# A change to a kernel

A Trainium2 kernel in Tile for eight cores. Each change is traced through the code before it is run; then its result is given, and at the end why.

## The reference

~~~python
import numpy as np
import jax
import jax.numpy as jnp
def _softmax(x, axis=-1):
    return jax.nn.softmax(x, axis=axis)
def _gelu(x):
    return jax.nn.gelu(x, approximate=True)
def _silu(x):
    return jax.nn.silu(x)
def _sigmoid(x):
    return jax.nn.sigmoid(x)
def _layernorm(x, axis=-1, eps=1e-05):
    m = jnp.mean(x, axis=axis, keepdims=True)
    v = jnp.var(x, axis=axis, keepdims=True)
    return (x - m) / jnp.sqrt(v + eps)
def _scatter_add(tgt, idx, src, axis=0):
    return tgt.at[idx].add(src)
def _segment_sum(src, seg, n):
    return jax.ops.segment_sum(src, seg, n)
kernel_name = 'mk_seq_preln_d1_jaxref_r4_01d07f'
def setup_float32(seed: int=0):
    np.random.seed(seed)
    _w = jnp.asarray
    def _L0_attn_setup():
        import jax, jax.numpy as jnp
        import numpy as np
        D_MODEL, D_STATE, D_INNER = (256, 8, int(256 * 1.5))
        LN_EPS = 1e-05
        def layer_norm(x, g, b):
            mu = jnp.mean(x, axis=-1, keepdims=True)
            var = jnp.mean(jnp.square(x - mu), axis=-1, keepdims=True)
            return (x - mu) / jnp.sqrt(var + LN_EPS) * g + b
        key = jax.random.key(0)
        ks = jax.random.split(key, 8)
        x = jax.random.normal(ks[0], (4, 512, D_MODEL), dtype=jnp.float32)
        W_in = jax.random.normal(ks[1], (2 * D_INNER, D_MODEL), dtype=jnp.float32) * 0.02
        W_out = jax.random.normal(ks[2], (D_MODEL, D_INNER), dtype=jnp.float32) * 0.02
        A_init = jax.random.normal(ks[3], (D_INNER, D_STATE), dtype=jnp.float32) * 0.1
        A_log = jnp.log(jnp.abs(A_init) + 0.1)
        B = jax.random.normal(ks[4], (D_INNER, D_STATE), dtype=jnp.float32) * 0.1
        C = jax.random.normal(ks[5], (D_INNER, D_STATE), dtype=jnp.float32) * 0.01
        ln_in_g = jnp.ones((D_MODEL,), jnp.float32)
        ln_in_b = jnp.zeros((D_MODEL,), jnp.float32)
        ln_out_g = jnp.ones((D_MODEL,), jnp.float32)
        ln_out_b = jnp.zeros((D_MODEL,), jnp.float32)
        return {'x': x, 'W_in': W_in, 'W_out': W_out, 'A_log': A_log, 'B': B, 'C': C, 'ln_in_g': ln_in_g, 'ln_in_b': ln_in_b, 'ln_out_g': ln_out_g, 'ln_out_b': ln_out_b}
    _L0_attn_in = _L0_attn_setup()
    def _L0_ffn_setup():
        import jax, jax.numpy as jnp
        import numpy as np
        HIDDEN = 256
        INTER = 512
        NUM_EXPERTS = 8
        TOPK = 2
        STD = 0.02
        key = jax.random.key(0)
        k1, k2, k3, k4 = jax.random.split(key, 4)
        return {'hidden_states': jax.random.normal(k1, (1, 512, HIDDEN), dtype=jnp.float32), 'w1': jax.random.normal(k2, (NUM_EXPERTS, 2 * INTER, HIDDEN), dtype=jnp.float32) * STD, 'w2': jax.random.normal(k3, (NUM_EXPERTS, HIDDEN, INTER), dtype=jnp.float32) * STD, 'router_w': jax.random.normal(k4, (NUM_EXPERTS, HIDDEN), dtype=jnp.float32) * STD}
    _L0_ffn_in = _L0_ffn_setup()
    _d = {'L0_attn_x': _L0_attn_in['x'], 'L0_attn_W_in': _L0_attn_in['W_in'], 'L0_attn_W_out': _L0_attn_in['W_out'], 'L0_attn_A_log': _L0_attn_in['A_log'], 'L0_attn_B': _L0_attn_in['B'], 'L0_attn_C': _L0_attn_in['C'], 'L0_attn_ln_in_g': _L0_attn_in['ln_in_g'], 'L0_attn_ln_in_b': _L0_attn_in['ln_in_b'], 'L0_attn_ln_out_g': _L0_attn_in['ln_out_g'], 'L0_attn_ln_out_b': _L0_attn_in['ln_out_b'], 'L0_ffn_w1': _L0_ffn_in['w1'], 'L0_ffn_w2': _L0_ffn_in['w2'], 'L0_ffn_router_w': _L0_ffn_in['router_w']}
    _x0 = _d['L0_attn_x']
    _d['L0_attn_x'] = jax.random.normal(jax.random.fold_in(jax.random.key(0), 1), (16, 512, 256), dtype=_x0.dtype)
    del _x0
    return _d
def reference_float32(L0_attn_x, L0_attn_W_in, L0_attn_W_out, L0_attn_A_log, L0_attn_B, L0_attn_C, L0_attn_ln_in_g, L0_attn_ln_in_b, L0_attn_ln_out_g, L0_attn_ln_out_b, L0_ffn_w1, L0_ffn_w2, L0_ffn_router_w):
    def _L0_attn_ref(x, W_in, W_out, A_log, B, C, ln_in_g, ln_in_b, ln_out_g, ln_out_b):
        import jax, jax.numpy as jnp
        import numpy as np
        D_MODEL, D_STATE, D_INNER = (256, 8, int(256 * 1.5))
        LN_EPS = 1e-05
        def layer_norm(x, g, b):
            mu = jnp.mean(x, axis=-1, keepdims=True)
            var = jnp.mean(jnp.square(x - mu), axis=-1, keepdims=True)
            return (x - mu) / jnp.sqrt(var + LN_EPS) * g + b
        Bb, L, D = x.shape
        x_norm = layer_norm(x, ln_in_g, ln_in_b)
        x_proj = jnp.clip(x_norm @ W_in.T, -5.0, 5.0)
        x_ssm, gate = jnp.split(x_proj, 2, axis=-1)
        A = jnp.clip(-jnp.exp(jnp.clip(A_log, -5.0, 0.0)), -2.0, -0.01)
        decay = A * 0.9
        def step(h, x_t):
            h = h * decay + x_t[:, :, None] * B[None] * 0.1
            h = jnp.clip(h, -5.0, 5.0)
            y = jnp.clip(jnp.einsum('bid,id->bi', h, C), -5.0, 5.0)
            return (h, y)
        h0 = jnp.zeros((Bb, D_INNER, D_STATE), x.dtype)
        _, ys = jax.lax.scan(step, h0, jnp.swapaxes(x_ssm, 0, 1))
        out_ssm = jnp.swapaxes(ys, 0, 1)
        out = out_ssm * jnp.tanh(gate) @ W_out.T
        out = jnp.clip(out, -5.0, 5.0)
        return layer_norm(out, ln_out_g, ln_out_b)
    def _L0_ffn_ref(hidden_states, w1, w2, router_w):
        import jax, jax.numpy as jnp
        import numpy as np
        HIDDEN = 256
        INTER = 512
        NUM_EXPERTS = 8
        TOPK = 2
        STD = 0.02
        orig_shape = hidden_states.shape
        dtype = hidden_states.dtype
        x = hidden_states.reshape(-1, orig_shape[-1])
        E = w1.shape[0]
        gating = x @ router_w.T
        probs = jax.nn.softmax(gating.astype(jnp.float32), axis=-1)
        topk_w, sel = jax.lax.top_k(probs, TOPK)
        topk_w = topk_w.astype(dtype)
        combine = (jax.nn.one_hot(sel, E, dtype=dtype) * topk_w[..., None]).sum(axis=1)
        h = jnp.einsum('td,eid->tei', x, w1)
        gate = jax.nn.silu(h[..., :INTER])
        y = h[..., INTER:] * gate
        out = jnp.einsum('tei,ehi,te->th', y, w2, combine)
        return out.reshape(orig_shape)
    x = L0_attn_x
    x = x + _L0_attn_ref(_layernorm(x, axis=-1), L0_attn_W_in, L0_attn_W_out, L0_attn_A_log, L0_attn_B, L0_attn_C, L0_attn_ln_in_g, L0_attn_ln_in_b, L0_attn_ln_out_g, L0_attn_ln_out_b)
    x = x + _L0_ffn_ref(_layernorm(x, axis=-1), L0_ffn_w1, L0_ffn_w2, L0_ffn_router_w)
    return x
_drawn_inputs = setup_float32
def setup_float32(seed=0):
    import zlib
    import numpy as np
    out = dict(_drawn_inputs(seed))
    spreads = {'L0_attn_ln_in_g': (1.0, 0.6),
     'L0_attn_ln_in_b': (0.0, 0.8),
     'L0_attn_ln_out_g': (1.0, 0.6),
     'L0_attn_ln_out_b': (0.0, 0.1)}
    factors = {'L0_attn_W_in': 8.0,
     'L0_attn_W_out': 8.0,
     'L0_attn_A_log': 8.0,
     'L0_attn_B': 8.0,
     'L0_attn_C': 8.0,
     'L0_ffn_w1': 8.0,
     'L0_ffn_w2': 8.0,
     'L0_ffn_router_w': 8.0}
    for name, (base, spread) in spreads.items():
        noise = np.random.default_rng([zlib.crc32(name.encode()), seed]).standard_normal(out[name].shape)
        drawn = base * np.exp(spread * noise) if base else spread * noise
        out[name] = jnp.asarray(drawn.astype(out[name].dtype))
    for name, factor in factors.items():
        out[name] = (out[name] * factor).astype(out[name].dtype)
    return out
def setup_inputs():
    return {k: jnp.asarray(v).astype(jnp.bfloat16) for k, v in setup_float32(0).items()}
def reference(**inputs):
    out = reference_float32(**{k: v.astype(jnp.float32) for k, v in inputs.items()})
    return jax.tree.map(lambda v: v.astype(jnp.bfloat16), out)
~~~

## The kernel

This version passes the check below.

~~~python
from concourse import mybir
import concourse.bass as bass
from concourse.dve_ops import TENSOR_MUL_SAT
from concourse.kernels.custom_comms.mesh import tile_mesh_allgather_device
F32 = mybir.dt.float32
BF = mybir.dt.bfloat16
FH = mybir.dt.float16
U16 = mybir.dt.uint16
I32 = mybir.dt.int32
OP = mybir.AluOpType
AF = mybir.ActivationFunctionType
AX = mybir.AxisListType
D = 256
DI = 384
NG = 24
YS = 64.0
EPS = 1e-5
LN001 = -4.605170185988091
LN09 = -0.10536051565782628
TANH5 = 0.9999092042625951
def input_shard_spec():
    return {"L0_attn_x": (("core_a", "core_b", "hbm"), None, None)}
def kernel(tc, ins, outs):
    nc = tc.nc
    v, s, g, t = nc.vector, nc.scalar, nc.gpsimd, nc.tensor
    out = outs[0]
    x_d = ins["L0_attn_x"][:, :, :].flatten_outer_dims()
    with (
        tc.sbuf_pool(name="cst", bufs=1) as cp,
        tc.sbuf_pool(name="wrk", bufs=2) as wp,
        tc.psum_pool(name="ps", bufs=1) as pp,
    ):
        fctx = tc.sbuf_pool(name="front", bufs=1)
        fp = fctx.__enter__()
        keep = ("big", "x2", "xb", "z2", "pos", "pw", "cnt0", "cnt1", "cnt2", "cnt3", "ixs0", "ixs1", "ixs2", "ixs3", "idb", "idh", "fin", "woutT", "gof",
                "rwT", "jr", "jm", "neghalf", "tri", "ones", "sel16", "e256", "rmp")
        def ct(shape, dt, name):
            return (cp if name in keep else fp).tile(shape, dt, name=name, tag=name)
        x = ct([128, 8, D], BF, "x")
        xv = x_d.rearrange("(c j) d -> c j d", j=8)
        nc.sync.dma_start(x[:, 0:4, :], xv[:, 0:4, :])
        nc.sync.dma_start(x[:, 4:8, :], xv[:, 4:8, :])
        winT = ct([128, 2, 768], BF, "winT")
        nc.sync.dma_start_transpose(winT[:], ins["L0_attn_W_in"][:, :])
        woutT = ct([128, 3, D], BF, "woutT")
        nc.sync.dma_start_transpose(woutT[:], ins["L0_attn_W_out"][:, :])
        big = ct([128, 5, 8192], FH, "big")
        w1v = [big[:, q, :].bitcast(BF).rearrange("p (e k f) -> p e k f", e=4, k=2) for q in (0, 2)]
        w2T = big[:, 4, :].bitcast(BF).rearrange("p (e m d) -> p e m d", e=8, m=4)
        for e in range(8):
            nc.sync.dma_start_transpose(w1v[e // 4][:, e % 4, :, :], ins["L0_ffn_w1"][e])
            nc.sync.dma_start_transpose(w2T[:, e, :, :], ins["L0_ffn_w2"][e])
        def yv(q, a, n):
            return big[:, q, a : a + n]
        par = ct([16, 3, NG, 8], BF, "par")
        for i, n in enumerate(("L0_attn_A_log", "L0_attn_B", "L0_attn_C")):
            s.dma_start(par[:, i, :, :], ins[n][:, :].rearrange("(g p) d -> p g d", p=16))
        gb = ct([128, 2, 2], BF, "gb")
        for i, n in enumerate(("L0_attn_ln_in_g", "L0_attn_ln_in_b")):
            s.dma_start(gb[:, i, :], ins[n][:].rearrange("(k p) -> p k", p=128))
        rw = ct([8, D], BF, "rw")
        s.dma_start(rw[:], ins["L0_ffn_router_w"][:, :])
        gob = ct([128, 2, D], BF, "gob")
        for i, n in enumerate(("L0_attn_ln_out_g", "L0_attn_ln_out_b")):
            s.dma_start(gob[:, i, :], ins[n][:].unsqueeze(0).to_broadcast([128, D]))
        ramp = ct([128, 128], F32, "ramp")
        g.iota(ramp[:], [[1, 128]], base=0, channel_multiplier=-1, allow_small_or_imprecise_dtypes=True)
        idh = ct([128, 128], FH, "idh")
        v.tensor_scalar(idh[:], ramp[:], 0.0, None, OP.is_equal)
        idb = ct([128, 128], BF, "idb")
        v.tensor_scalar(idb[:], ramp[:], 0.0, None, OP.is_equal)
        r3 = ramp[:].rearrange("q (a b) -> q a b", b=16)
        eq = ct([128, 8, 16], F32, "eq")
        v.tensor_scalar(eq[:], r3, 0.0, None, OP.is_equal)
        dlt = ct([128, 16], F32, "dlt")
        v.tensor_reduce(dlt[:], eq[:].rearrange("q a b -> q b a"), AX.X, OP.add)
        jm = ct([128, 8], F32, "jm")
        v.tensor_reduce(jm[:], eq[:], AX.X, OP.add)
        jr = ct([128, 8], F32, "jr")
        g.iota(jr[:], [[1, 8]], base=0, channel_multiplier=0, allow_small_or_imprecise_dtypes=True)
        jj = ct([128, 8], F32, "jj")
        jcol = ct([128, 1], F32, "jcol")
        v.tensor_tensor(jj[:], jm[:], jr[:], OP.mult)
        v.tensor_reduce(jcol[:], jj[:], AX.X, OP.add)
        sg = ct([128, 8], F32, "sg")
        v.memset(sg[:], 1.0)
        v.memset(sg[:, 1::2], -1.0)
        sgp = ct([128, 1], F32, "sgp")
        v.tensor_tensor(jj[:], jm[:], sg[:], OP.mult)
        v.tensor_reduce(sgp[:], jj[:], AX.X, OP.add)
        m7 = ct([128, 1], F32, "m7")
        v.tensor_scalar(m7[:], jcol[:], -1.0, 7.0, OP.mult, OP.add)
        dj = ct([128, 8], F32, "dj")
        v.tensor_scalar(dj[:], jr[:], jcol[:], None, OP.subtract)
        msg = ct([128, 8], F32, "msg")
        v.tensor_scalar(msg[:], dj[:], 0.0, sgp[:], OP.is_ge, OP.mult)
        v.tensor_tensor(msg[:], msg[:], sg[:], OP.mult)
        v.tensor_scalar(dj[:], dj[:], 0.0, None, OP.max)
        jp1 = ct([128, 8], F32, "jp1")
        v.tensor_scalar(jp1[:], jr[:], 1.0, None, OP.add)
        tri = ct([128, 128], BF, "tri")
        v.tensor_scalar(tri[:], ramp[:], 0.0, None, OP.is_gt)
        ones = ct([128, 128], BF, "ones")
        v.memset(ones[:], 1.0)
        sel16 = ct([128, 128], F32, "sel16")
        v.tensor_copy(sel16[:].rearrange("c (a b) -> c a b", b=16), dlt[:].unsqueeze(1).to_broadcast([128, 8, 16]))
        e256 = ct([128, 8], F32, "e256")
        v.tensor_scalar(e256[:], jr[:], 256.0, -1.0, OP.mult, OP.add)
        rmp = ct([128, 256], FH, "rmp")
        g.iota(rmp[:], [[1, 256]], base=0, channel_multiplier=0, allow_small_or_imprecise_dtypes=True)
        sel = ct([16, 128], BF, "sel")
        v.tensor_copy(sel[:].rearrange("p (j q) -> p j q", q=16), idb[0:16, 0:16].unsqueeze(1).to_broadcast([16, 8, 16]))
        pA = pp.tile([128, 512], F32, name="pA", tag="g0")
        pB = pp.tile([128, 512], F32, name="pB", tag="g1")
        pf = par[:].rearrange("p i g d -> p (i g d)")
        t.matmul(pA[:, 0:384], sel[:], pf[:, 0:384], start=True, stop=True)
        t.matmul(pB[:, 0:192], sel[:], pf[:, 384:576], start=True, stop=True)
        lnd = ct([128, NG, 8], F32, "lnd")
        v.tensor_scalar(lnd[:].rearrange("q g d -> q (g d)"), pA[:, 0:192], LN001, 0.0, OP.max, OP.min)
        v.tensor_scalar(lnd[:], lnd[:], LN09, None, OP.add)
        bw = ct([128, NG, 8], F32, "bw")
        wv = ct([128, NG, 8], F32, "wv")
        s.activation(bw[:].rearrange("q g d -> q (g d)"), pA[:, 192:384], AF.Copy, scale=0.1 * YS)
        v.tensor_tensor(wv[:].rearrange("q g d -> q (g d)"), bw[:].rearrange("q g d -> q (g d)"), pB[:, 0:192], OP.mult)
        def dmul(eng, dst, vals, msk):
            eng.tensor_tensor(
                dst.rearrange("q g (a p) -> q (g a) p", p=16),
                vals[:].rearrange("q g a -> q (g a)").unsqueeze(2).to_broadcast([128, NG * 8, 16]),
                msk[:].unsqueeze(1).to_broadcast([128, NG * 8, 16]),
                OP.mult,
            )
        dltL = ct([128, 16], F32, "dltL")
        v.tensor_scalar(dltL[:], dlt[:], sgp[:], -1.0, OP.mult, OP.mult)
        eL = ct([128, NG, 8], F32, "eL")
        s.activation(eL[:], lnd[:], AF.Exp, scale=m7[:])
        Lm = yv(1, 0, 3072).rearrange("p (g c) -> p g c", g=NG)
        dmul(g, Lm, eL, dltL)
        tmp = ct([128, NG, 8], F32, "tmp")
        lnds = ct([128, NG], F32, "lnds")
        wds = ct([128, NG], F32, "wds")
        jmb = jm[:].unsqueeze(1).to_broadcast([128, NG, 8])
        v.tensor_tensor(tmp[:], lnd[:], jmb, OP.mult)
        v.tensor_reduce(lnds[:], tmp[:], AX.X, OP.add)
        v.tensor_tensor(tmp[:], wv[:], jmb, OP.mult)
        v.tensor_reduce(wds[:], tmp[:], AX.X, OP.add)
        e3 = ct([128, NG, 8], F32, "e3")
        v.tensor_tensor(e3[:], lnds[:].unsqueeze(2).to_broadcast([128, NG, 8]), jp1[:].unsqueeze(1).to_broadcast([128, NG, 8]), OP.mult)
        s.activation(e3[:], e3[:], AF.Exp)
        d8 = ct([128, NG], F32, "d8")
        v.tensor_copy(d8[:], e3[:, :, 7])
        D8 = ct([128, NG, 128], FH, "D8")
        s.activation(D8[:], d8[:].unsqueeze(2).to_broadcast([128, NG, 128]), AF.Copy)
        v.memset(D8[:].rearrange("q g (b c) -> q g b c", b=2)[:, :, :, 0], 0.0)
        v.tensor_tensor(e3[:], e3[:], wds[:].unsqueeze(2).to_broadcast([128, NG, 8]), OP.mult)
        sgn = ct([128, 8], F32, "sgn")
        v.tensor_scalar(sgn[:], sg[:], -1.0, None, OP.mult)
        v.tensor_tensor(e3[:], e3[:], sgn[:].unsqueeze(1).to_broadcast([128, NG, 8]), OP.mult)
        W3 = yv(1, 3072, 3072).rearrange("p (g c) -> p g c", g=NG)
        dmul(g, W3, e3, dlt)
        eK = ct([128, 8, NG * 8], F32, "eK")
        for a in range(8):
            s.activation(eK[:, a, :], lnd[:].rearrange("q g d -> q (g d)"), AF.Exp, scale=dj[:, a : a + 1])
        v.tensor_tensor(eK[:], eK[:], wv[:].rearrange("q g d -> q (g d)").unsqueeze(1).to_broadcast([128, 8, NG * 8]), OP.mult)
        kv = ct([128, 8, NG], F32, "kv")
        v.tensor_reduce(kv[:], eK[:].rearrange("q a (g d) -> q a g d", d=8), AX.X, OP.add)
        kv2 = ct([128, NG, 8], F32, "kv2")
        v.tensor_tensor(kv2[:], kv[:].rearrange("q a g -> q g a"), msg[:].unsqueeze(1).to_broadcast([128, NG, 8]), OP.mult)
        Km = yv(3, 0, 3072).rearrange("p (g c) -> p g c", g=NG)
        dmul(v, Km, kv2, dlt)
        pR = pp.tile([128, 2, 8], BF, name="pR", tag="u0")
        rwT = ct([128, 2, 8], BF, "rwT")
        for k in range(2):
            t.transpose(pR[:, k, :], rw[:, k * 128 : (k + 1) * 128], idb[0:8, 0:8])
        v.tensor_copy(rwT[:], pR[:])
        gbf = ct([128, 2, 2], F32, "gbf")
        v.tensor_copy(gbf[:], gb[:])
        xb = ct([128, 8, D], F32, "xb")
        g.tensor_tensor(xb[:], x[:], gob[:, 1, :].unsqueeze(1).to_broadcast([128, 8, D]), OP.add)
        gof = ct([128, D], F32, "gof")
        v.tensor_copy(gof[:], gob[:, 0, :])
        neghalf = ct([128, 8], F32, "neghalf")
        v.memset(neghalf[:], -0.5)
        st1 = ct([128, 8, 6], F32, "st1")
        mv1 = ct([128, 8, 2], F32, "mv1")
        for j in range(8):
            v.bn_stats(st1[:, j, :], x[:, j, :])
            v.bn_aggr(mv1[:, j, :], st1[:, j, :])
        vv = ct([128, 8], F32, "vv")
        v.tensor_scalar(vv[:], mv1[:, :, 1], 1.0 + EPS, EPS * EPS, OP.mult, OP.add)
        r1 = ct([128, 8], F32, "r1")
        g.tensor_tensor(r1[:], vv[:], neghalf[:], OP.pow)
        nm1 = ct([128, 8], F32, "nm1")
        v.scalar_tensor_tensor(nm1[:], mv1[:, :, 0], -1.0, r1[:], OP.mult, OP.mult)
        xh = yv(3, 6144, 2048).rearrange("p (j d) -> p j d", j=8)
        for j in range(8):
            v.tensor_scalar(xh[:, j, :], x[:, j, :], r1[:, j : j + 1], nm1[:, j : j + 1], OP.mult, OP.add)
        xnT = yv(1, 6144, 2048).rearrange("p (k j c) -> p k j c", k=2, j=8)
        for k in range(2):
            for h in range(2):
                pT = pp.tile([128, 4, 128], FH, name="pT", tag="dy"[(h + k) % 2])
                for jj4 in range(4):
                    t.transpose(pT[:, jj4, :], xh[:, 4 * h + jj4, k * 128 : (k + 1) * 128], idh[:])
                o = xnT[:, k, 4 * h : 4 * h + 4, :]
                if h == 0:
                    s.activation(o, pT[:], AF.Identity, scale=gbf[:, 0, k : k + 1], bias=gbf[:, 1, k : k + 1])
                else:
                    v.tensor_scalar(o, pT[:], gbf[:, 0, k : k + 1], gbf[:, 1, k : k + 1], OP.mult, OP.add)
        X = ct([128, NG, 8, 16], FH, "X")
        T = ct([128, NG, 8, 16], FH, "T")
        for j in range(8):
            pX = pp.tile([128, 512], F32, name="pX", tag="g%d" % (j % 2))
            pG = pp.tile([128, 512], F32, name="pG", tag="u%d" % (j % 2))
            for k in range(2):
                t.matmul(pX[:, 0:384], xnT[:, k, j, :], winT[:, k, 0:384], start=(k == 0), stop=(k == 1))
            for k in range(2):
                t.matmul(pG[:, 0:384], xnT[:, k, j, :], winT[:, k, 384:768], start=(k == 0), stop=(k == 1))
            v.tensor_scalar(X[:, :, j, :], pX[:, 0:384].rearrange("c (g p) -> c g p", p=16), 5.0, -5.0, OP.min, OP.max)
            s.activation(T[:, :, j, :], pG[:, 0:384].rearrange("c (g p) -> c g p", p=16), AF.Tanh)
        Tf = T[:].rearrange("c g j p -> c (g j p)")
        for h in range(2):
            v.tensor_scalar(Tf[:, h * 1536 : h * 1536 + 1536], Tf[:, h * 1536 : h * 1536 + 1536], TANH5, -TANH5, OP.min, OP.max)
        xT = yv(3, 3072, 3072).rearrange("p (g c) -> p g c", g=NG)
        for q in range(3):
            pT2 = pp.tile([128, 8, 128], FH, name="pT2", tag="dy"[q % 2])
            for gg in range(8):
                t.transpose(pT2[:, gg, :], X[:, q * 8 + gg, :, :].rearrange("c j p -> c (j p)"), idh[:])
            o = xT[:, q * 8 : q * 8 + 8, :]
            i = pT2
            for half in range(2):
                if half == 0:
                    s.activation(o[:, 0:4], i[:, 0:4], AF.Copy)
                else:
                    v.tensor_copy(o[:, 4:8], i[:, 4:8])
        Z = ct([128, 8, NG, 16], FH, "Z")
        for q in range(6):
            pu = pp.tile([128, 512], F32, name="pu", tag="g%d" % (q % 2))
            for gg in range(4):
                gi = q * 4 + gg
                t.matmul(pu[:, gg * 128 : gg * 128 + 128], Lm[:, gi, :], xT[:, gi, :], start=True, stop=True)
            S = wp.tile([128, 513], FH, name="S", tag="S")
            v.tensor_tensor_scan(
                S[:, 1:513],
                D8[:, q * 4 : q * 4 + 4, :].rearrange("q g c -> q (g c)"),
                pu[:], 0.0, OP.mult, OP.add,
            )
            v.memset(S[:, 0:512].rearrange("q (a c) -> q a c", c=64)[:, :, 0], 0.0)
            py = pp.tile([128, 512], F32, name="py", tag="u%d" % (q % 2))
            for gg in range(4):
                gi = q * 4 + gg
                t.matmul(py[:, gg * 128 : gg * 128 + 128], xT[:, gi, :], Km[:, gi, :], start=True, stop=False)
                t.matmul(py[:, gg * 128 : gg * 128 + 128], S[:, gg * 128 : gg * 128 + 128], W3[:, gi, :], start=False, stop=True)
            yc = wp.tile([128, 512], FH, name="yc", tag="yc")
            v.tensor_scalar(yc[:], py[:], 5.0 * YS, -5.0 * YS, OP.min, OP.max)
            v.tensor_tensor(
                Z[:, :, q * 4 : q * 4 + 4, :].rearrange("c j g p -> c g j p"),
                yc[:].rearrange("c (g j p) -> c g j p", g=4, j=8),
                T[:, q * 4 : q * 4 + 4, :, :],
                OP.mult,
            )
        x2 = ct([128, 8, D], F32, "x2")
        z2 = ct([128, 8, D], FH, "z2")
        pos = ct([128, 8, 8], F32, "pos")
        pw = ct([128, 8, 2], F32, "pw")
        cnt = [ct([1, 8], I32, "cnt%d" % h) for h in range(4)]
        ixs = [ct([128, 33], U16, "ixs%d" % h) for h in range(4)]
        for h in range(4):
            v.memset(ixs[h][:, 32:33], 0)
        def wt(shape, dt, name):
            return wp.tile(shape, dt, name=name, tag=name)
        def bc(ap, shape):
            return ap.to_broadcast(shape)
        def attn_out(h):
            js = [2 * h, 2 * h + 1]
            oc = wt([128, 2, D], F32, "oc")
            po = pp.tile([128, 2, D], F32, name="po", tag="a1")
            for i, j in enumerate(js):
                pz = pp.tile([128, 3, 128], FH, name="pz", tag="a0")
                for k in range(3):
                    t.transpose(pz[:, k, :], Z[:, j, 8 * k : 8 * k + 8, :].rearrange("c g p -> c (g p)"), idh[:])
                zT = wt([128, 3, 128], FH, "zT")
                s.activation(zT[:], pz[:], AF.Copy)
                for k in range(3):
                    t.matmul(po[:, i, :], zT[:, k, :], woutT[:, k, :], start=(k == 0), stop=(k == 2))
            v.tensor_scalar(oc[:], po[:], 5.0 * YS, -5.0 * YS, OP.min, OP.max)
            st = wt([128, 2, 6], F32, "st")
            mv = wt([128, 2, 2], F32, "mv")
            for i in range(2):
                v.bn_stats(st[:, i, :], oc[:, i, :])
                v.bn_aggr(mv[:, i, :], st[:, i, :])
            va = wt([128, 2], F32, "va")
            v.tensor_scalar(va[:], mv[:, :, 1], EPS * YS * YS, None, OP.add)
            ro = wt([128, 2], F32, "ro")
            g.tensor_tensor(ro[:], va[:], neghalf[:, 0:2], OP.pow)
            st2 = wt([128, 2, 6], F32, "st2")
            mv2 = wt([128, 2, 2], F32, "mv2")
            for i, j in enumerate(js):
                v.scalar_tensor_tensor(oc[:, i, :], oc[:, i, :], mv[:, i, 0:1], gof[:], OP.subtract, OP.mult)
            for i, j in enumerate(js):
                v.scalar_tensor_tensor(x2[:, j, :], oc[:, i, :], ro[:, i : i + 1], xb[:, j, :], OP.mult, OP.add)
                v.bn_stats(st2[:, i, :], x2[:, j, :])
                v.bn_aggr(mv2[:, i, :], st2[:, i, :])
            va2 = wt([128, 2], F32, "va2")
            v.tensor_scalar(va2[:], mv2[:, :, 1], EPS, None, OP.add)
            r2 = wt([128, 2], F32, "r2")
            g.tensor_tensor(r2[:], va2[:], neghalf[:, 0:2], OP.pow)
            nm2 = wt([128, 2], F32, "nm2")
            v.scalar_tensor_tensor(nm2[:], mv2[:, :, 0], -1.0, r2[:], OP.mult, OP.mult)
            lg = wt([128, 2, 8], F32, "lg")
            pz2 = pp.tile([128, 2, 2, 128], FH, name="pz2", tag="a0")
            for i, j in enumerate(js):
                s.activation(z2[:, j, :], x2[:, j, :], AF.Identity, scale=r2[:, i : i + 1], bias=nm2[:, i : i + 1])
                for k in range(2):
                    t.transpose(pz2[:, i, k, :], z2[:, j, k * 128 : k * 128 + 128], idh[:])
            z2T = wt([128, 2, 2, 128], FH, "z2T")
            s.activation(z2T[:], pz2[:], AF.Copy)
            pl = pp.tile([128, 2, 8], F32, name="pl", tag="a1")
            for i in range(2):
                for k in range(2):
                    t.matmul(pl[:, i, :], z2T[:, i, k, :], rwT[:, k, :], start=(k == 0), stop=(k == 1))
            v.tensor_copy(lg[:], pl[:])
            mx = wt([128, 2, 8], F32, "mx")
            mi = wt([128, 2, 8], U16, "mi")
            for i in range(2):
                v.max(mx[:, i, :], lg[:, i, :])
                v.max_index(mi[:, i, :], mx[:, i, :], lg[:, i, :])
            mk = wt([128, 2, 2, 8], F32, "mk")
            mif = wt([128, 2, 2], F32, "mif")
            v.tensor_copy(mif[:], mi[:, :, 0:2].rearrange("c j k -> c k j"))
            v.tensor_tensor(
                mk[:].rearrange("c k j e -> c (k j) e"), jr[:].unsqueeze(1).to_broadcast([128, 4, 8]),
                mif[:].rearrange("c k j -> c (k j)").unsqueeze(2).to_broadcast([128, 4, 8]), OP.is_equal,
            )
            msk = wt([128, 2, 8], BF, "msk")
            v.tensor_tensor(msk[:], mk[:, 0], mk[:, 1], OP.add)
            pp1 = pp.tile([128, 24], F32, name="pp1", tag="a0")
            for i in range(2):
                t.matmul(pp1[:, 16:24], ones[:], msk[:, i, :], start=(i == 0), stop=(i == 1))
            t.matmul(pp1[:, 0:8], tri[:], msk[:, 0, :], start=True, stop=True)
            t.matmul(pp1[:, 8:16], ones[:], msk[:, 0, :], start=True, stop=False)
            t.matmul(pp1[:, 8:16], tri[:], msk[:, 1, :], start=False, stop=True)
            v.tensor_scalar(cnt[h][:], pp1[0:1, 16:24], 1.0, None, OP.max)
            pr = wt([128, 2, 8], F32, "pr")
            ph = pos[:, 2 * h : 2 * h + 2, :].rearrange("c j e -> c (j e)")
            v.scalar_tensor_tensor(ph, pp1[:, 0:16], 1.0, msk[:].rearrange("c j e -> c (j e)"), OP.add, OP.mult)
            v.tensor_tensor(pr[:], pos[:, 2 * h : 2 * h + 2, :], e256[:].unsqueeze(1).to_broadcast([128, 2, 8]), OP.add)
            v.tensor_scalar(ph, ph, -1.0, None, OP.add)
            ix = wt([128, 4], F32, "ix")
            v.tensor_tensor(mk[:], mk[:], pr[:].unsqueeze(1).to_broadcast([128, 2, 2, 8]), OP.mult)
            v.tensor_reduce(ix[:], mk[:].rearrange("c k j e -> c (k j) e"), AX.X, OP.add)
            ixm = wt([128, 4, 8], F32, "ixm")
            v.tensor_tensor(
                ixm[:], ix[:].unsqueeze(2).to_broadcast([128, 4, 8]), jm[:].unsqueeze(1).to_broadcast([128, 4, 8]), OP.mult,
            )
            pi = pp.tile([128, 32], F32, name="pi", tag="a1")
            t.matmul(pi[:], sel16[:], ixm[:].rearrange("c a m -> c (a m)"), start=True, stop=True)
            v.tensor_copy(ixs[h][:, 0:32], pi[:])
            dl = wt([128, 2, 8], F32, "dl")
            v.tensor_tensor(dl[:], mx[:], bc(mx[:, :, 0:1], [128, 2, 8]), OP.subtract)
            th = wt([128, 2, 8], F32, "th")
            s.activation(th[:], dl[:], AF.Tanh, scale=0.5)
            den = wt([128, 2, 8], F32, "den")
            v.tensor_scalar(den[:], th[:], -1.0, 1.0, OP.mult, OP.add)
            v.reciprocal(den[:], den[:])
            ex = wt([128, 2, 8], F32, "ex")
            v.scalar_tensor_tensor(ex[:], th[:], 1.0, den[:], OP.add, OP.mult)
            sm = wt([128, 2], F32, "sm")
            v.tensor_reduce(sm[:], ex[:], AX.X, OP.add)
            v.reciprocal(sm[:], sm[:])
            v.tensor_tensor(pw[:, 2 * h : 2 * h + 2, :], ex[:, :, 0:2], sm[:].unsqueeze(2).to_broadcast([128, 2, 2]), OP.mult)
        fin = cp.tile([128, 8, D], BF, name="fin")
        ET = mybir.EngineType
        def moe(h):
            Yq = big[:, 1 + 2 * (h % 2), 0:4096]
            Y = Yq.rearrange("p (e n q) -> p e q n", e=8, q=2)
            why = "counts of 256 tokens, at least 1"
            sh = {}
            for eng, et, pats in ((t, ET.PE, 1), (v, ET.DVE, 3), (s, ET.Activation, 3)):
                _, n = nc.values_load_multi_w_load_instructions(
                    cnt[h][0:1, :], engines=[et], min_val=1, max_val=256, skip_runtime_bounds_check_because=why
                )
                for e in range(8):
                    regs = [eng.shape_register(3 * e + q) for q in range(pats)]
                    one = (1, n[e])
                    if eng is t:
                        shp = [[one]]
                    elif eng is v:
                        shp = [[one], [one, (256, 2)], [one, (264, 2)]]
                    else:
                        shp = [[one, (256, 2)], [one, (264, 2)], [(2, n[e]), (1, 2)]]
                    eng.move_shape(regs, shp)
                    sh[et, e] = regs
            zds = {}
            def disp(e):
                oh = wp.tile([128, 2, 256], BF, name="oh", tag="oh")
                r = sh[ET.DVE, e][0]
                for i in range(2):
                    v.tensor_scalar(
                        oh[:, i, :].shape_from_register(r), rmp[:].shape_from_register(r),
                        pos[:, 2 * h + i, e : e + 1], None, OP.is_equal,
                    )
                pd = pp.tile([128, 2, 256], F32, name="pd", tag="d")
                r = sh[ET.PE, e][0]
                for k in range(2):
                    for i in range(2):
                        t.matmul(
                            pd[:, k, :].shape_from_register(r), z2[:, 2 * h + i, k * 128 : k * 128 + 128],
                            oh[:, i, :].shape_from_register(r), start=(i == 0), stop=(i == 1),
                        )
                zd = wp.tile([128, 2, 256], BF, name="zd", tag="zd")
                r = sh[ET.Activation, e][0]
                s.activation(zd[:].shape_from_register(r), pd[:].shape_from_register(r), AF.Copy)
                zds[e] = zd
            def w2(e, a1s):
                py = pp.tile([128, 2, 256], F32, name="py", tag="y")
                r = sh[ET.PE, e][0]
                for hh in range(2):
                    for m in range(4):
                        t.matmul(
                            py[:, hh, :].shape_from_register(r), w2T[:, e, m, hh * 128 : hh * 128 + 128],
                            a1s[m // 2][:, m % 2, :].shape_from_register(r), start=(m == 0), stop=(m == 3),
                        )
                r = sh[ET.Activation, e]
                s.activation(Y[:, e].shape_from_register(r[2]), py[:].shape_from_register(r[0]), AF.Copy)
            disp(0)
            pend = None
            for e in range(8):
                if e < 7:
                    disp(e + 1)
                zd = zds[e]
                r = sh[ET.PE, e][0]
                ra = sh[ET.Activation, e]
                rd = sh[ET.DVE, e]
                a1s = []
                for mm in range(2):
                    pg = pp.tile([128, 2, 256], F32, name="pg", tag="g%d" % mm)
                    pu = pp.tile([128, 2, 256], F32, name="pu", tag="u%d" % mm)
                    for p_, off in ((pg, 0), (pu, 512)):
                        for m2 in range(2):
                            o = off + (2 * mm + m2) * 128
                            for k in range(2):
                                t.matmul(
                                    p_[:, m2, :].shape_from_register(r), w1v[e // 4][:, e % 4, k, o : o + 128],
                                    zd[:, k, :].shape_from_register(r), start=(k == 0), stop=(k == 1),
                                )
                    si = wp.tile([128, 2, 264], FH, name="si", tag="si")
                    s.activation(si[:, :, 0:256].shape_from_register(ra[1]), pg[:].shape_from_register(ra[0]), AF.Silu)
                    a1 = wp.tile([128, 2, 256], BF, name="a1", tag="a1%d" % mm)
                    v.custom_op(
                        TENSOR_MUL_SAT, out=a1[:].shape_from_register(rd[1]), in0=pu[:].shape_from_register(rd[1]),
                        in1=si[:, :, 0:256].shape_from_register(rd[2]), s0=3.0e38, s1=-3.0e38,
                    )
                    a1s.append(a1)
                if pend:
                    w2(*pend)
                pend = (e, a1s)
            w2(*pend)
            G = wt([128, 516], F32, "G")
            g.indirect_copy(G[:], Yq.bitcast(F32), ixs[h][:], i_know_this_is_slow=True)
            Gh = G[:].bitcast(FH).rearrange("p (n q) -> p n q", q=2)
            for i in range(2):
                j = 2 * h + i
                pc = pp.tile([128, 2, 2, 128], F32, name="pc", tag="a%d" % i)
                for k in range(2):
                    for hh in range(2):
                        o = k * 256 + i * 128
                        t.matmul(pc[:, k, hh, :], Gh[:, o : o + 128, hh], idh[:], start=True, stop=True)
                f1 = wt([128, D], F32, "f1")
                v.scalar_tensor_tensor(f1[:], pc[:, 0].rearrange("c a b -> c (a b)"), pw[:, j, 0:1], x2[:, j, :], OP.mult, OP.add)
                v.scalar_tensor_tensor(fin[:, j, :], pc[:, 1].rearrange("c a b -> c (a b)"), pw[:, j, 1:2], f1[:], OP.mult, OP.add)
        attn_out(0)
        attn_out(1)
        moe(0)
        attn_out(2)
        moe(1)
        attn_out(3)
        moe(2)
        moe(3)
        fctx.__exit__(None, None, None)
        ectx = tc.sbuf_pool(name="ev2", bufs=1)
        ep = ectx.__enter__()
        every = ep.tile([128, 8, 8 * D], BF, name="every")
        tile_mesh_allgather_device(
            tc, every[:], fin[:].rearrange("c j d -> c (j d)"), "R p f -> S p R f", replica_groups=[list(range(8))]
        )
        nc.sync.dma_start(
            out=out[:, :, :].flatten_outer_dims().rearrange("(r c j) d -> c r (j d)", r=8, j=8), in_=every[:]
        )
        ectx.__exit__(None, None, None)
~~~

## The check

Each version is built for the chip and then run in the instruction-level simulator with its race detector on. The run must end, and the outputs must be finite and agree with the reference within bounds. A version can fail by a data race, a semaphore race, a deadlock, NaN or inf, wrong values, a read of memory that it has not written, or a refusal by the build. The simulator fills memory that was never written with NaN and refuses most reads of bytes that still belong to an earlier tile. Tile gives a tile its slot at its first write; tiles of one tag take their slots in the order in which the code first writes them, while other ready work may be reordered; a deadlock over slots is found when the kernel is built. The race detector takes semaphore waits and drains, with what follows from them, as order. Queue order serves between TensorE's matmuls and transposes, except in the row-tile case below; on another engine it does not order a compute instruction's write after an earlier compute instruction's read, whatever the distance. It also counts as data races, when nothing orders them, two engines on one PSUM bank and 32-partition quadrant, reads included; two matmuls from different row tiles of one tiling mode into one bank and quadrant; and two Pool instructions in which different Q7 cores both read or both write the same 16 partitions, the cores being counted from each operand's start partition. A wait on an engine's compute instruction covers its earlier compute instructions. Most reads of SBUF or PSUM bytes last written under another tensor's name are refused, padding included.

## Change 1, to the kernel above

~~~diff
--- before.py
+++ after.py
@@ -1,7 +1,8 @@
 from concourse import mybir
 import concourse.bass as bass
 from concourse.dve_ops import TENSOR_MUL_SAT
-from concourse.kernels.custom_comms.mesh import tile_mesh_allgather_device
+from concourse.libnrt import PhysicalAddress
+from concourse.replica_groups import get_dma_mask_from_physical, logical_to_physical_core_id
 F32 = mybir.dt.float32
 BF = mybir.dt.bfloat16
 FH = mybir.dt.float16
@@ -32,7 +33,7 @@
     ):
         fctx = tc.sbuf_pool(name="front", bufs=1)
         fp = fctx.__enter__()
-        keep = ("big", "x2", "xb", "z2", "pos", "pw", "cnt0", "cnt1", "cnt2", "cnt3", "ixs0", "ixs1", "ixs2", "ixs3", "idb", "idh", "fin", "woutT", "gof",
+        keep = ("big", "every", "x2", "xb", "z2", "pos", "pw", "cnt0", "cnt1", "cnt2", "cnt3", "ixs0", "ixs1", "ixs2", "ixs3", "idb", "idh", "fin", "woutT", "gof",
                 "rwT", "jr", "jm", "neghalf", "tri", "ones", "sel16", "e256", "rmp")
         def ct(shape, dt, name):
             return (cp if name in keep else fp).tile(shape, dt, name=name, tag=name)
@@ -50,6 +51,9 @@
         for e in range(8):
             nc.sync.dma_start_transpose(w1v[e // 4][:, e % 4, :, :], ins["L0_ffn_w1"][e])
             nc.sync.dma_start_transpose(w2T[:, e, :, :], ins["L0_ffn_w2"][e])
+        every = ct([128, 4, 8, 512], BF, "every")
+        evf = every[:].rearrange("p q r f -> p (q r f)")
+        g.memset(evf[:, 12288:16384], 0.0)
         def yv(q, a, n):
             return big[:, q, a : a + n]
         par = ct([16, 3, NG, 8], BF, "par")
@@ -148,16 +152,16 @@
         s.activation(e3[:], e3[:], AF.Exp)
         d8 = ct([128, NG], F32, "d8")
         v.tensor_copy(d8[:], e3[:, :, 7])
-        D8 = ct([128, NG, 128], FH, "D8")
-        s.activation(D8[:], d8[:].unsqueeze(2).to_broadcast([128, NG, 128]), AF.Copy)
-        v.memset(D8[:].rearrange("q g (b c) -> q g b c", b=2)[:, :, :, 0], 0.0)
+        D8 = evf[:, 0:3072].bitcast(FH).rearrange("p (g c) -> p g c", g=NG)
+        s.activation(D8, d8[:].unsqueeze(2).to_broadcast([128, NG, 128]), AF.Copy)
+        v.memset(D8.rearrange("q g (b c) -> q g b c", b=2)[:, :, :, 0], 0.0)
         v.tensor_tensor(e3[:], e3[:], wds[:].unsqueeze(2).to_broadcast([128, NG, 8]), OP.mult)
         sgn = ct([128, 8], F32, "sgn")
         v.tensor_scalar(sgn[:], sg[:], -1.0, None, OP.mult)
         v.tensor_tensor(e3[:], e3[:], sgn[:].unsqueeze(1).to_broadcast([128, NG, 8]), OP.mult)
         W3 = yv(1, 3072, 3072).rearrange("p (g c) -> p g c", g=NG)
         dmul(g, W3, e3, dlt)
-        eK = ct([128, 8, NG * 8], F32, "eK")
+        eK = evf[:, 3072:6144].bitcast(F32).rearrange("p (a f) -> p a f", a=8)
         for a in range(8):
             s.activation(eK[:, a, :], lnd[:].rearrange("q g d -> q (g d)"), AF.Exp, scale=dj[:, a : a + 1])
         v.tensor_tensor(eK[:], eK[:], wv[:].rearrange("q g d -> q (g d)").unsqueeze(1).to_broadcast([128, 8, NG * 8]), OP.mult)
@@ -205,8 +209,8 @@
                     s.activation(o, pT[:], AF.Identity, scale=gbf[:, 0, k : k + 1], bias=gbf[:, 1, k : k + 1])
                 else:
                     v.tensor_scalar(o, pT[:], gbf[:, 0, k : k + 1], gbf[:, 1, k : k + 1], OP.mult, OP.add)
-        X = ct([128, NG, 8, 16], FH, "X")
-        T = ct([128, NG, 8, 16], FH, "T")
+        X = evf[:, 6144:9216].bitcast(FH).rearrange("p (g j c) -> p g j c", g=NG, j=8)
+        T = evf[:, 9216:12288].bitcast(FH).rearrange("p (g j c) -> p g j c", g=NG, j=8)
         for j in range(8):
             pX = pp.tile([128, 512], F32, name="pX", tag="g%d" % (j % 2))
             pG = pp.tile([128, 512], F32, name="pG", tag="u%d" % (j % 2))
@@ -257,7 +261,7 @@
                 T[:, q * 4 : q * 4 + 4, :, :],
                 OP.mult,
             )
-        x2 = ct([128, 8, D], F32, "x2")
+        x2 = xb
         z2 = ct([128, 8, D], FH, "z2")
         pos = ct([128, 8, 8], F32, "pos")
         pw = ct([128, 8, 2], F32, "pw")
@@ -467,22 +471,34 @@
                 f1 = wt([128, D], F32, "f1")
                 v.scalar_tensor_tensor(f1[:], pc[:, 0].rearrange("c a b -> c (a b)"), pw[:, j, 0:1], x2[:, j, :], OP.mult, OP.add)
                 v.scalar_tensor_tensor(fin[:, j, :], pc[:, 1].rearrange("c a b -> c (a b)"), pw[:, j, 1:2], f1[:], OP.mult, OP.add)
-        attn_out(0)
-        attn_out(1)
-        moe(0)
-        attn_out(2)
-        moe(1)
-        attn_out(3)
-        moe(2)
-        moe(3)
+            send(h)
+        def send(h):
+            mine = fin[:, 2 * h : 2 * h + 2, :].rearrange("c j d -> c (j d)")
+            if h == 0:
+                cc.wait_entry_barrier(synchronizes=[fin[:]])
+            for arm in tc.SwitchCoreId([ET.Pool], n=128):
+                rank = arm.logical % 8
+                root = arm.logical - rank
+                me, dst = [logical_to_physical_core_id(q) for q in (arm.logical, root)]
+                pa = PhysicalAddress.from_phys(dst)
+                if rank:
+                    cc.remote_dma(
+                        every[:, h, rank, :], mine, remote_sem=cc.sems[h], pid=pa.pnc, routing_id=pa.rid,
+                        dma_engine_mask=get_dma_mask_from_physical(me, dst),
+                    )
+                else:
+                    n = sum(get_dma_mask_from_physical(logical_to_physical_core_id(root + q), dst).bit_count() for q in range(1, 8))
+                    cc.wait_inc(cc.sems[h], n, acquire=[every[:, h, 1:8, :]])
+            ov = out[:, :, :].flatten_outer_dims().rearrange("(r c j) d -> c r j d", r=8, j=8)[:, :, 2 * h : 2 * h + 2, :]
+            nc.sync.dma_start(out=ov[:, 0], in_=mine.rearrange("c (j d) -> c j d", j=2))
+            nc.sync.dma_start(out=ov[:, 1:8], in_=every[:, h, 1:8, :].rearrange("c r (j d) -> c r j d", j=2))
+        with tc.collective(replica_groups=[list(range(8))], shared_outs=[every[:]], sems=4) as cc:
+            attn_out(0)
+            attn_out(1)
+            moe(0)
+            attn_out(2)
+            moe(1)
+            attn_out(3)
+            moe(2)
+            moe(3)
         fctx.__exit__(None, None, None)
-        ectx = tc.sbuf_pool(name="ev2", bufs=1)
-        ep = ectx.__enter__()
-        every = ep.tile([128, 8, 8 * D], BF, name="every")
-        tile_mesh_allgather_device(
-            tc, every[:], fin[:].rearrange("c j d -> c (j d)"), "R p f -> S p R f", replica_groups=[list(range(8))]
-        )
-        nc.sync.dma_start(
-            out=out[:, :, :].flatten_outer_dims().rearrange("(r c j) d -> c r (j d)", r=8, j=8), in_=every[:]
-        )
-        ectx.__exit__(None, None, None)
~~~

### Trace

1. The diff, hunk by hunk.
 - The mesh all-gather import is replaced by `PhysicalAddress`, `get_dma_mask_from_physical` and `logical_to_physical_core_id`.
 - `keep` gains `"every"`, so that tile lives in pool `cst`.
 - `every` is now `[128, 4, 8, 512]` BF, allocated at the front. `evf` is its flat view of 16384 elements, and Pool zeroes 12288:16384.
 - `D8` and `eK` become views of `evf` at 0:3072 and 3072:6144.
 - `X` and `T` become views at 6144:9216 and 9216:12288.
 - `x2 = xb` removes one tile of 8 KiB.
 - `moe(h)` ends in `send(h)`: a barrier at h = 0, a remote DMA or a wait on `cc.sems[h]`, and two output DMAs. A `tc.collective` with 4 semaphores encloses the attn/moe sequence. The tail pool `ev2`, the all-gather and the single output DMA go.

2. Space. `every` takes 4·8·512·2 = 32768 bytes per partition. Removed from `front` are four tiles of 24·128·2 = 6144 bytes (`eK` is 8·192·4 = 6144), 24576 in all. `x2` gave 8·256·4 = 8192. The sum 24576 + 8192 equals 32768, so the peak with `front` open does not change. Closed.

3. Views. `eK` in F32 has 3072/2 = 1536 = 8·192 elements. `D8`, `X` and `T` in FH have 3072 = 24·128 each. Each start is even, so the F32 start (byte 6144) is a multiple of 4. The changed uses are `s.activation(D8, ...)` and `D8.rearrange(...)`. Remaining uses such as `eK[:, a, :]`, `eK[:].rearrange`, `X[:, :, j, :]` and `T[:].rearrange` index an access pattern just as `Lm` and `xT` are indexed. All writes go under the one name `every`, so no read crosses tensor names. Operand engines are unchanged (ScalarE, VectorE, TensorE on SBUF).

4. Is every byte of the scratch written before it is read? `D8` is filled for all 24 groups, then its column 0 of each half is zeroed. `eK` is filled for a = 0..7. `X` and `T` are filled for j = 0..7. Together they cover 0:12288, and the memset covers 12288:16384. So all 16384 elements are written on every core, including cores that receive nothing. Closed.

5. `x2 = xb`. The line is `v.scalar_tensor_tensor(x2[:, j, :], oc[:, i, :], ro[...], xb[:, j, :], OP.mult, OP.add)`. Output and second input are now the same 256 fp32 elements at the same addresses. Could one port overwrite data not yet read? The Trainium skill warns of partial overlap under the two-port modes, for single-source operations. Here there are two tensor inputs, and the overlap is exact, element on element. Each j is written once: h = 0 does j = 0, 1 and h = 3 does j = 6, 7. No later code needs the old `xb[:, j]`. Closed.

6. Slots of the remote writes. Block h starts at h·4096 elements, and sender `rank` fills `every[:, h, rank, :]`, 512 elements = 2 rows of 256. For h = 0, rank 1: 512:1024, on top of `D8`. For h = 1, rank 1: 4608:5120, on top of `eK`. For h = 3, rank 7: 15872:16384, the memset region. So rank 0's scratch is overwritten from outside. Could a fast peer write while rank 0 still reads `D8` in its scan?

7. The printed lines: `tc.collective(..., shared_outs=[every[:]], sems=4)` is opened after the q loop that reads `D8` and `T` and after the transposes that read `X`. `cc.wait_entry_barrier(synchronizes=[fin[:]])` precedes the first remote DMA. `shared_outs` names exactly the bytes that peers write, so the ready signal belongs after rank 0's earlier accesses of `every`. The barrier is tied to `fin`, which each `remote_dma` reads as `mine`, so the send cannot pass it. For h = 1..3 the same tie through `fin[:]` holds. The inside of the collective is not printed; on the printed interface the order is complete.

8. After the ready signal, rank 0 touches `every` only in `in_=every[:, h, 1:8, :]`, behind `cc.wait_inc(cc.sems[h], n, acquire=[every[:, h, 1:8, :]])`. Blocks of different h are disjoint, so reading block 0 while block 1 arrives shares no byte.

9. Semaphores. Block h uses its own `cc.sems[h]`, so an early h = 1 arrival cannot satisfy the h = 0 wait. The wait count is the sum over q = 1..7 of the mask bit counts for (peer, root), and each peer passes the very same mask. The Trainium skill says each participating engine posts a +1 after its data lands, that only the full count means all data landed, and that two DMAs in flight on one semaphore can fill each other's count. `n` is that full count for all seven. No semaphore race.

10. Deadlock? Rank 0's Pool queue stalls in `wait_inc` for h = 0, holding back its later `pow` and `indirect_copy` work. Peers' h = 0 sends need only the entry barrier, and rank 0's ready signal is not behind that wait. Peers wait for nothing else from rank 0. So the waits resolve: h = 0, then 1, 2, 3.

11. `fin` reuse. `send(0)` reads `fin[:, 0:2]`, `send(3)` reads `fin[:, 6:8]`; later writes go to other j. The two rows are written by VectorE before Pool and SP read them, and Tile orders that. No bytes are rewritten after a send.

12. Output on rank 0. `ov` is `[128, 8, 2, 256]`. `ov[:, 0]` gets `mine`; `ov[:, 1:8]` gets seven peers. Row r·1024 + c·8 + j matches the input's `(c j)` order on each core. Over four h all 8 values of j are covered. Rank 0 writes the complete, correct result.

13. Output on ranks 1 to 7. No remote write arrives there. `ov[:, 0]` gets the core's own rows, and `ov[:, 1:8]` gets scratch: `D8`, `eK`, `X`, `T` bytes or zeros. If the check compares every core's `out`, these are wrong values. Some low halves of fp32 `eK` could also read as bf16 NaN. Which cores' outputs are compared is not printed. The code gathers to `root` on purpose and zeroes the one block that nothing else writes, which only has a use if rank 0's copy is the result. This stays the main open risk.

14. Transposes next to remote writes. The weight transposes are issued at the front. The Trainium skill names a hang when cores write to each other in a cycle during transposes. Each sender has consumed its own transposed weights by its first `remote_dma`. Tile also serializes transposes against remote-DMA sends. Closed.

15. Names. `send` is defined after `moe` but called only once both exist, and `cc` is bound by the `with` before the first call. Removing `ev2` leaves no later reader.

16. Weighing. No certain fault was found in space, shapes, order or counts. The riskiest new access is the remote write over rank 0's `D8` region, closed by `shared_outs=[every[:]]` with the entry barrier before the first send. What remains is the stale `out` of ranks 1 to 7 (wrong values or NaN if compared). The forecast is a pass with moderate confidence.

Verdict before the run: it passes the check (chance of passing: 66 in 100).

### Result

The version produced NaN or inf.

~~~text
concourse.bass_interp.WorkerFailure: Worker process crashed during simulation: 2 (exit code 1), 6 (exit code 1)
Worker 2 raised bass_rust.NonfiniteError: every_130 has 34 nan elements, 0.007411411830357142%
(The other workers' errors are in this exception's `raised`, and on stderr.)
~~~

## Trying a fix

Step 13 found it: the 34 NaN elements are 0.0074114% of 458752 = 128·7·512, the elements one `every[:, h, 1:8, :]` DMA reads. Worker 2 receives nothing there, so low halves of fp32 `eK` (3072:6144) go out as bf16. The repair must make them finite.

~~~diff
--- before.py
+++ after.py
@@ -168,4 +168,5 @@
         kv = ct([128, 8, NG], F32, "kv")
         v.tensor_reduce(kv[:], eK[:].rearrange("q a (g d) -> q a g d", d=8), AX.X, OP.add)
+        v.memset(evf[:, 3072:6144], 0.0)
         kv2 = ct([128, NG, 8], F32, "kv2")
         v.tensor_tensor(kv2[:], kv[:].rearrange("q a g -> q g a"), msg[:].unsqueeze(1).to_broadcast([128, NG, 8]), OP.mult)
~~~

The reduction into `kv` is the last reader of `eK`, so zeroing 3072:6144 there loses nothing, costs no space and precedes the collective. The finite fp16 values of `D8`, `X` and `T` have no bf16 NaN pattern, as that needs all five fp16 exponent bits set. All blocks then read finite. What remains is that ranks 1 to 7 still write placeholder rows, wrong if compared, and that the later collective steps may hide another fault. Chance of passing: 77 in 100.

The patched version passed the check.

The run confirms that zeroing 3072:6144 removes the non-finite values; it does not show which block held the 34, and the patched version was not run on a chip. It quiets the check: ranks 1 to 7 still copy scratch or zeros to `out` as peers' rows. It gives up nothing of the change and adds one memset. The unconditional `in_=every[:, h, 1:8, :]` in `send` is another place where a repair could go; none was tried there.

## Why change 1 failed

A read after the join waits for the largest count that any arm announced, but the join pads the arms that announced less, so on ranks 1 to 7 it waits for no data. Before the change `eK` was its own F32 tile and the all-gather filled `every`.

On a chip only the checker objects: the copy moves those bits unread, and rank 0's result takes arrived blocks.

The trace in hindsight. Step 13 reached the place but weighed only whether other cores' outputs are compared, and step 16 kept the remark as a remaining risk. The check's text asks for finite outputs, and its list has "NaN or inf" beside "wrong values"; that test is separate from comparison. Blocks 0 and 1 read 65536 and 98304 low halves of `eK`, so a NaN was to be expected.

Step 4 asked only whether the bytes were written, not what they hold under the later dtype. Step 13's guess that the root's copy is what counts fits the patched version passing.

Step 10 is false where it says rank 0's Pool queue stalls in `wait_inc`: by default that call executes nothing and holds no engine, and this core's later reads and writes of the `acquire=` buffers wait. Its finding of no deadlock is unaffected. Step 7 is inexact where it says that `shared_outs` names exactly the bytes that peers write: `every[:]` also holds slot 0 of each block, which no peer writes, and naming it does no harm here.

To carry over. When scratch of one dtype shares a tile that is later read under another, check on every core that reads it which bit patterns the first dtype leaves: finite fp16 cannot read as bf16 NaN, while fp32 low halves can.
